# A change to a kernel

A Trainium2 kernel in raw Bass. Each change is traced through the code before it is run; then its result is given, and at the end why.

## The inputs

From the reference program:

~~~python
kernel_name = 'mk_xattn_seq_d4_seqx_r4_a7e5f8'
~~~

The reference program's inputs, by name, type and shape:

~~~text
x: float32 [16, 128, 256]
ctx_1024: float32 [16, 128, 256]
itok_BxS2_4_31999: int32 [16, 128]
ctxb_2048x64: float32 [16, 128, 64]
mask_BxSxS2_fk0: float32 [16, 128, 128]
L0_xattn_Wq: float32 [256, 256]
L0_xattn_bq: float32 [256]
L0_xattn_Wk: float32 [256, 256]
L0_xattn_bk: float32 [256]
L0_xattn_Wv: float32 [256, 256]
L0_xattn_bv: float32 [256]
L0_xattn_Wo: float32 [256, 256]
L0_xattn_bo: float32 [256]
L0_xattn_Wg: float32 [256, 256]
L0_xattn_bg: float32 [256]
L0_xattn_W1: float32 [1024, 256]
L0_xattn_b1: float32 [1024]
L0_xattn_W2: float32 [256, 1024]
L0_xattn_b2: float32 [256]
L0_xattn_g1: float32 [256]
L0_xattn_be1: float32 [256]
L0_xattn_g2: float32 [256]
L0_xattn_be2: float32 [256]
L1_xattn_norm1_w: float32 [256]
L1_xattn_norm1_b: float32 [256]
L1_xattn_norm2_w: float32 [256]
L1_xattn_norm2_b: float32 [256]
L1_xattn_norm3_w: float32 [256]
L1_xattn_norm3_b: float32 [256]
L1_xattn_gamma1: float32 [256]
L1_xattn_gamma2: float32 [256]
L1_xattn_fc1_w: float32 [4, 256]
L1_xattn_fc1_b: float32 [4]
L1_xattn_fc2_w: float32 [256, 4]
L1_xattn_fc2_b: float32 [256]
L2_xattn_Wq: float32 [256, 256]
L2_xattn_bq: float32 [256]
L2_xattn_Wk: float32 [256, 256]
L2_xattn_bk: float32 [256]
L2_xattn_Wv: float32 [256, 256]
L2_xattn_bv: float32 [256]
L2_xattn_W1: float32 [1024, 256]
L2_xattn_b1: float32 [1024]
L2_xattn_W2: float32 [256, 1024]
L2_xattn_b2: float32 [256]
L2_xattn_ln_g: float32 [256]
L2_xattn_ln_b: float32 [256]
L3_xattn_A: float32 [64, 64]
L3_xattn_Bmat: float32 [256, 64]
L3_xattn_Cmat: float32 [64, 256]
L3_xattn_W_in: float32 [256, 256]
L3_xattn_b_in: float32 [256]
L3_xattn_W_qkv: float32 [768, 256]
L3_xattn_b_qkv: float32 [768]
L3_xattn_W_o: float32 [256, 256]
L3_xattn_b_o: float32 [256]
L3_xattn_W_prog: float32 [256, 64]
L3_xattn_b_prog: float32 [256]
L3_xattn_g1: float32 [256]
L3_xattn_beta1: float32 [256]
L3_xattn_g2: float32 [256]
L3_xattn_beta2: float32 [256]
~~~

## The kernel

This version passes the check below. Parts that the changes do not touch are left out, as marked.

~~~python
from contextlib import ExitStack
import concourse.bass as bass
from concourse import mybir
ALU = mybir.AluOpType
ACT = mybir.ActivationFunctionType
AX = mybir.AxisListType
F32 = mybir.dt.float32
P = 128
B = 16
D = 256
DC = D // P
FF = 1024
FC = FF // P
PAIR = 2
NT = B // PAIR
PT = PAIR * P
SS = 64
PP = 64
EPS = 1e-5
NEG = -1e9
COLS = {}
_at = 0
# ... lines 23 to 29 left out
NCOL = _at
ROWS = {n: k for k, n in enumerate(["bo_bg", "L0_b2", "n2w", "n2b_all", "gamma2", "n3w", "L2_g", "L2_b_b2", "L3_bo",
                                    "b_prog", "bg", "gamma1", "n3b", "L2_b2"])}
KEPT = 10
TENSOR_ORDER = """
# ... lines 35 to 80 left out
VECTOR_ORDER = """
# ... lines 82 to 154 left out
SCALAR_ORDER = """
# ... lines 156 to 179 left out
GPSIMD_ORDER = """
# ... lines 181 to 205 left out
LOAD_ORDER = """
# ... lines 207 to 209 left out
def parse(order):
    words = [word.split(".") for word in order.split()]
    return [(at[0], int(at[1:]), tuple(int(x) if x.isdigit() else x for x in step)) for at, *step in words]
PROGRAM = {"p": parse(TENSOR_ORDER), "d": parse(VECTOR_ORDER), "a": parse(SCALAR_ORDER), "g": parse(GPSIMD_ORDER)}
LOADS = [(at[0], int(at[1])) for at in (word.split(".") for word in LOAD_ORDER.split())]
def program(engine):
    return PROGRAM[engine]
def count(engine, *kinds):
    return {x: n + 1 for n, x in enumerate(x for x in program(engine) if x[2][0] in kinds)}
W_BANKS, S_BANKS = 4, 4
PROBS, TURNED, NORMED, MOMENTS = 6, 6, 3, 4
LAYER = {"A": "L0", "B": "L2", "C": "L3"}
KEYS = {"A": "H", "B": "J", "C": "K"}
QUERIES = {"A": "H", "B": "B", "C": "C"}
ROUNDS = [x for x in program("p") if x[2][0] == "score" and x[0] in LAYER]
FILLS = [x for x in program("p") if x not in set(ROUNDS)]
FILL_AT = {x: n for n, x in enumerate(FILLS)}
EMPTIED = {e: {x: n for n, x in enumerate(program(e)) if x in FILL_AT} for e in "da"}
ROUND_AT = {x: n for n, x in enumerate(ROUNDS)}
QUADS = [(s, i, 4 * (step[1] if len(step) > 1 else 0) + j) for s, i, step in ROUNDS for j in range(4)]
QUAD_AT = {x: n for n, x in enumerate(QUADS)}
MAXED, RSUMMED = count("d", "max"), count("d", "rec")
EXPED = {x: n + 1 for n, x in enumerate(x for x in program("a") if x[2][0] == "exp" and x[0] != "M")}
WEIGHED = count("g", "nrm")
STATED, NORM_AT = count("d", "stat"), count("d", "norm")
RSTD = count("g", "rstd")
JOBS = ("xb", "x2b", "x3b", "crg", "skip", "x5b", "x6b", "x7b")
SUMMED = count("g", *JOBS)
NORMS = [x for x in program("d") if x[2][0] == "norm"]
def network(nc, a, out):
    with ExitStack() as ctx:
        def sb(name, shape, dt=F32):
            return ctx.enter_context(nc.sbuf_tensor(name, shape, dt))
        def bank(name):
            return ctx.enter_context(nc.psum_tensor(name, [P, 512], F32))
        def sem(name):
            return ctx.enter_context(nc.semaphore(name))
        def weight(name, k, n):
            return sb(name, [P, k, n])
        wq = {l: weight(f"{l}_wq", DC, D) for l in ("L0", "L2", "L3")}
        wk = {l: weight(f"{l}_wk", DC, D) for l in ("L0", "L2", "L3")}
# ... lines 251 to 260 left out
        a_t = sb("a_t", [SS, SS])
        w_last = sb("w_last", [P, D])
# ... lines 263 to 270 left out
        half = sb("half", [P, PAIR])
        mean_w = sb("mean_w", [P, 1])
        means = sb("means", [P, B])
        x_in = sb("x_in", [P, PAIR, D])
        c_in = sb("c_in", [P, PAIR, D])
        bias = sb("bias", [P, 2, PAIR, P])
        cT = sb("cT", [P, 2, DC, PT])
# ... lines 278 to 292 left out
        hidden = sb("hidden", [P, FC * PT])
# ... lines 294 to 302 left out
        probs = sb("probs", [P, PROBS * 4 * P])
        e_at = [probs[:, n * 4 * P:(n + 1) * 4 * P].rearrange("p (j k) -> p j k", j=4) for n in range(PROBS)]
        probsT = sb("probsT", [P, TURNED, 4, P])
        nmx, total, rtotal = (sb(n, [P, PROBS, 4]) for n in ("nmx", "total", "rtotal"))
        x7_all = sb("x7_all", [P, B, D])
        u_all = sb("u_all", [SS, P, B])
        w_in = x7_all[:, B - DC:B, :]
        rows_apart = x7_all[:, 0:len(ROWS) - KEPT, :]
        w_state = probs[0:SS, 0:P * B].rearrange("p (t b) -> p t b", b=B)
        prog = hidden[:, 0:B * PP].rearrange("p (b s) -> p b s", b=B)
        stT = hidden[:].rearrange("p (b t) -> p b t", b=B)
        s_bank = [bank(f"scores_bank_{n}") for n in range(S_BANKS)]
        w_bank = [bank(f"work_bank_{n}") for n in range(W_BANKS)]
        first_loaded, rows_loaded = sem("first_loaded"), sem("rows_loaded")
        l0_loaded, rest_loaded = sem("l0_loaded"), sem("rest_loaded")
        ct_loaded = [sem(f"ct_loaded_{n}") for n in range(2)]
        x_loaded, c_loaded, mask_loaded = sem("x_loaded"), sem("c_loaded"), sem("mask_loaded")
        prog_loaded, out_stored = sem("prog_loaded"), sem("out_stored")
        set_up, set_up_dve, set_up_pe = sem("set_up"), sem("set_up_dve"), sem("set_up_pe")
        rows_ready = sem("rows_ready")
        filled = sem("filled")
        drained = [sem(f"drained_{n}") for n in range(W_BANKS)]
        scored, maxed, exped = sem("scored"), sem("maxed"), sem("exped")
        rsummed, weighed = sem("rsummed"), sem("weighed")
        stated, rstd_ready, normed = sem("stated"), sem("rstd_ready"), sem("normed")
        summed, biased = sem("summed"), sem("biased")
        dve_link, pool_link, dve_waited = sem("dve_link"), sem("pool_link"), sem("dve_waited")
        stepped, silued = sem("stepped"), sem("silued")
        prog_meant, means_ready = sem("prog_meant"), sem("means_ready")
        states_ready, last_filled, last_added = sem("states_ready"), sem("last_filled"), sem("last_added")
        def rows_over(name):
            return rows[:, ROWS[name]:ROWS[name] + 1, :].broadcast_to([P, PAIR, D])
        def row(name):
            n = ROWS[name]
            return rows[:, n, :] if n < KEPT else rows_apart[:, n - KEPT, :]
        def col(name, c):
            return cols[:, COLS[name] + c:COLS[name] + c + 1]
        def by_batch(d):
            return d[:].rearrange("p (b n) -> p b n", b=PAIR)
        def x7(i):
            return x7_all[:, PAIR * i:PAIR * i + PAIR, :]
        def bank_of(s, i, *step):
            return w_bank[FILL_AT[s, i, step] % W_BANKS]
        def filled_at(s, i, *step):
            return filled, FILL_AT[s, i, step] + 1
        def done(s, i, *step):
            if step == ("ct",):
                return ct_loaded[i % 2], 16 * (i // 2) + 16
            n = FILL_AT[s, i, step]
            return drained[n % W_BANKS], n // W_BANKS + 1
        def emptied_last(fills):
            out = []
            for e in "da":
                mine = [x for x in fills if x in EMPTIED[e]]
                if mine:
                    s, i, step = max(mine, key=EMPTIED[e].get)
                    out.append(done(s, i, *step))
            return out
        def done_sem(s, i, step):
            return drained[FILL_AT[s, i, step] % W_BANKS]
        def scored_at(s, i, q):
            return scored, QUAD_AT[s, i, q] // 4 + 1
        def normed_at(i, s, key, b=PAIR - 1):
            return normed, (NORM_AT[s, i, ("norm", key)] - 1) * PAIR + b + 1
        def summed_at(s, i, job):
            return summed, SUMMED[s, i, (job,)]
        def norm_slot(s, i, key):
            return xn[:, (NORM_AT[s, i, ("norm", key)] - 1) % NORMED]
        def stat_slot(s, i, key):
            return (STATED[s, i, ("stat", key)] - 1) % MOMENTS
        def quad_slot(s, i, q):
            return QUAD_AT[s, i, q] % PROBS
        def turn_slot(s, i, q):
            return probsT[:, QUAD_AT[s, i, q] % TURNED]
        def turn_before(s, i, q):
            n = QUAD_AT[s, i, q] - PROBS
            return QUADS[n] if n >= 0 else None
        def heads_of(s, q):
            if s == "C":
                return [(2 * b + c, b, c, None) for b in range(PAIR) for c in range(DC)]
            return [(2 * c + e, q // 4, c, e) for c in range(DC) for e in range(2)]
        FIRST_LOADS = [(ident[:], a["ident"]), (cols[:], a["cols"]), (masks[:], a["masks"]),
                       (wq["L0"][:], a["L0_wq"]), (wv["L0"][:], a["L0_wv"]), (wk["L0"][:], a["L0_wk"])]
        ROW_LOADS = [(rows[:].rearrange("p r d -> p (r d)"), a["rows"][:, 0:KEPT * D].broadcast_to([P, KEPT * D])),
# ... lines 387 to 391 left out
        REST_LOADS = [(w_in, a["L3_w_in"]), (bmat[:], a["L3_bmat"]), (causal[:], a["causal"]), (a_t[:], a["a_t"]),
                      (wk["L2"][:], a["L2_wk"]), (wv["L2"][:], a["L2_wv"]), (wk["L3"][:], a["L3_wk"]),
                      (wv["L3"][:], a["L3_wv"]),
                      (wq["L2"][:], a["L2_wq"]), (w1["L2"][:], a["L2_w1"]), (w2["L2"][:], a["L2_w2"]),
                      (wq["L3"][:], a["L3_wq"]), (wo["L3"][:], a["L3_wo"]), (w_last[0:SS, :], a["cmat"]),
                      (w_last[SS:P, :], a["wprog"])]
        block = ctx.enter_context(nc.Block())
        @block.sync
        def _(sp):
            def load_x(i):
                sp.dma_start(x_in[:], a["x"][bass.ds(i * PAIR, PAIR)].rearrange("b s d -> s b d"))\
                    .then_inc(x_loaded, 16)
            def load_c(i):
                sp.dma_start(c_in[:], a["ctx"][bass.ds(i * PAIR, PAIR)].rearrange("b s d -> s b d"))\
                    .then_inc(c_loaded, 16)
            def load_ct(i):
                sp.dma_start(cT[:, i % 2].rearrange("p c (b t) -> p (c b) t", b=PAIR), a["ctxT"][i])\
                    .then_inc(ct_loaded[i % 2], 16)
            def load_mask(i):
                sp.dma_start(bias[:, i % 2], a["mask"][bass.ds(i * PAIR, PAIR)].rearrange("b q k -> q b k"))\
                    .then_inc(mask_loaded, 16)
            load_x(0)
            for t, src in FIRST_LOADS:
                sp.dma_start(t, src).then_inc(first_loaded, 16)
            load_c(0)
            load_mask(0)
            load_ct(0)
            for t, src in ROW_LOADS:
                sp.dma_start(t, src).then_inc(rows_loaded, 16)
            for t, src in L0_LOADS:
                sp.dma_start(t, src).then_inc(l0_loaded, 16)
            for t, src in REST_LOADS:
                sp.dma_start(t, src).then_inc(rest_loaded, 16)
            for what, i in LOADS:
                if what == "mask":
                    sp.wait_ge(biased, i)
                    if i > 1:
                        sp.wait_ge(maxed, max(MAXED["A", i - 2, ("max", q)] for q in range(8)))
                    load_mask(i)
                elif what == "c":
                    sp.wait_ge(*normed_at(i - 1, "G", "c"))
                    load_c(i)
                elif what == "t":
                    if i > 1:
                        sp.wait_ge(filled, max(FILL_AT["A", i - 2, ("out",)], FILL_AT["J", i - 2, ("k",)],
                                               FILL_AT["J", i - 2, ("v",)]) + 1)
                    load_ct(i)
                else:
                    sp.wait_ge(*normed_at(i - 1, "H", "x"))
                    sp.wait_ge(*summed_at("A", i - 1, "xb"))
                    load_x(i)
            sp.wait_ge(*done("C", NT - 1, "drive"))
            sp.dma_start(prog, a["prog"].rearrange("b s k -> s b k")).then_inc(prog_loaded, 16)
            for j in range(NT):
                sp.wait_ge(last_added, j + 1)
                sp.dma_start(out[bass.ds(j * PAIR, PAIR)].rearrange("b s d -> s b d"), x7(j)).then_inc(out_stored, 16)
            sp.wait_ge(out_stored, 16 * NT)
        @block.tensor
        def _(pe):
            waited = {}
            def ready(of, n):
                if waited.get(of.name, 0) < n:
                    waited[of.name] = n
                    pe.wait_ge(of, n)
            def open_bank(s, i, step):
                n = FILL_AT[s, i, step]
                if n >= W_BANKS:
                    ready(drained[n % W_BANKS], n // W_BANKS)
                return w_bank[n % W_BANKS]
            def flip(s, i, step):
                key = step[1]
                if key == "x4":
                    ready(*done("M", i, "self"))
                    src = x4[:, i % 2]
                elif key == "o":
                    for at in emptied_last([("B", i, ("mix", b)) for b in range(PAIR)]):
                        ready(*at)
                else:
                    src = norm_slot(s, i, "c" if key == "cn" else key)
                d = open_bank(s, i, step)
                for b in range(PAIR):
                    if key not in ("x4", "o"):
                        ready(*normed_at(i, s, "c" if key == "cn" else key, b))
                    for c in range(DC):
                        if key == "o":
                            mm = nc.tensor.transpose(d[:, b * D + c * P:b * D + c * P + P],
                                                     qT["B"][:, c, b * P:b * P + P], ident[:])
                        else:
                            mm = nc.tensor.transpose(d[:, c * PT + b * P:c * PT + b * P + P],
                                                     src[:, b, c * P:c * P + P], ident[:])
                mm.then_inc(filled, 1)
            def project(s, i, step, w, xT, m0=0):
                d = open_bank(s, i, step)
                for m in range(2):
                    for k in range(DC):
                        mm = nc.tensor.matmul(d[:, m * PT:m * PT + PT], w[:, k, (m0 + m) * P:(m0 + m) * P + P],
                                              xT[:, k, :], start=(k == 0), stop=(k == DC - 1))
                mm.then_inc(filled, 1)
            def project_rows(s, i, step, *terms):
                d = open_bank(s, i, step)
                for b in range(PAIR):
                    todo = [(xT[:, k, b * P:b * P + P], w[:, k, :]) for xT, w in terms for k in range(w.shape[1])]
                    for n, (xT, w) in enumerate(todo):
                        mm = nc.tensor.matmul(d[:, b * D:b * D + D], xT, w, start=(n == 0), stop=(n == len(todo) - 1))
                mm.then_inc(filled, 1)
            def scores(s, i, step):
# ... lines 498 to 502 left out
                        ready(exped, EXPED[t, j, ("exp", last)])
                    else:
                        ready(maxed, MAXED[t, j, ("max", last)])
                ready(*done(KEYS[s], i, "k"))
                ready(*done(QUERIES[s], i, "q"))
                if s == "C":
                    for b in range(PAIR):
# ... lines 510 to 513 left out
                                mm = nc.tensor.matmul(s_bank[g][:, at:at + P], qT["C"][of, c, b * P:b * P + P],
                                                      k3T[of, c, b * P:b * P + P], start=True, stop=True)
# ... lines 516 to 524 left out
            def mix(s, i, step):
# ... lines 526 to 542 left out
                mm.then_inc(filled, 1)
            pe.wait_ge(first_loaded, 16 * len(FIRST_LOADS))
            loaded = {"l0": False, "rest": False}
            def need(what):
                if not loaded[what]:
                    loaded[what] = True
                    if what == "l0":
                        pe.wait_ge(l0_loaded, 16 * len(L0_LOADS))
                    else:
                        pe.wait_ge(rest_loaded, 16 * len(REST_LOADS))
            def drive_weight():
                need("rest")
                d = s_bank[0]
                for m in range(DC):
                    for k in range(DC):
                        nc.tensor.matmul(d[:, m * SS:m * SS + SS], w_in[:, k, m * P:m * P + P], bmat[:, k, :],
                                         start=(k == 0), stop=(k == DC - 1))
                for k in range(DC):
                    mm = nc.tensor.matmul(d[0:SS, 128:129], bmat[:, k, :], col("L3_bin", k),
                                          start=(k == 0), stop=(k == DC - 1))
                mm.then_inc(set_up_pe, 1)
            for s, i, step in program("p"):
                kind, key = step[0], step[1] if len(step) > 1 else None
                if s in "JBKC":
                    need("rest")
                if kind == "flip":
                    flip(s, i, step)
                elif kind == "q":
                    ready(*done(s, i, "flip", {"H": "x", "B": "x4", "C": "x6"}[s]))
# ... lines 572 to 591 left out
                elif kind == "score" and s in LAYER:
                    if (s, i) == ("B", 0) and key == 0:
                        t, j, before = ROUNDS[ROUND_AT[s, i, step] - 1]
                        ready(maxed, MAXED[t, j, ("max", 4 * before[1] + 3)])
                        drive_weight()
                        pe.wait_ge(set_up_dve, 2)
                    scores(s, i, step)
                elif kind == "score":
# ... lines 600 to 665 left out
                        mm = nc.tensor.matmul(d[0:SS, 0:PT], w_drive[:, k, :], actT["C"][:, k, :],
                                              start=(k == 0), stop=(k == DC - 1))
                    mm.then_inc(filled, 1)
            pe.wait_ge(*done("C", NT - 1, "drive"))
            for n in range(4):
                lo = 32 * n - 1 if n else 0
                dst = s_bank[n][0:SS, 0:512] if n else s_bank[n][0:SS, B:512]
                mm = nc.tensor.matmul(dst, a_t[:], u_all[:, lo:32 * n + 31, :], start=True, stop=(n == 0),
                                      skip_group_check=True)
            for t in range(1, P):
                if t == 2:
                    for w in range(W_BANKS):
                        pe.wait_ge(drained[w], len(range(w, len(FILLS), W_BANKS)))
                    pe.wait_ge(prog_loaded, 16)
                    for b in range(B):
                        means_mm = nc.tensor.matmul(w_bank[3][SS:P, b:b + 1], prog[:, b, :], mean_w[:], start=True,
                                                    stop=True)
                    means_mm.then_inc(prog_meant, 1)
                if t > 1:
                    pe.wait_ge(silued, t - 1)
                    mm = nc.tensor.matmul(s_bank[t // 32][0:SS, (t % 32) * B:(t % 32) * B + B], a_t[:],
                                          w_state[:, t - 1, :], start=False, stop=True, skip_group_check=True)
                mm.then_inc(stepped, 1)
            pe.wait_ge(means_ready, 2)
            for n in range(NT):
                pe.wait_ge(states_ready, n // 2 + 1)
                if n >= 3:
                    pe.wait_ge(last_added, n - 2)
                for b in range(PAIR):
                    mm = nc.tensor.matmul(w_bank[n % 3][:, b * D:b * D + D], stT[:, PAIR * n + b, :], w_last[:],
                                          start=True, stop=True)
                mm.then_inc(last_filled, 1)
        @block.gpsimd
        def _(pool):
            nc.gpsimd.memset(half[:], -0.5)
            nc.gpsimd.memset(mean_w[:], 1.0 / P)
            nc.gpsimd.memset(h4[:], 1.0).then_inc(set_up, 1)
            nc.gpsimd.memset(vpad["A"][:], 0.0).then_inc(set_up, 1)
            nc.gpsimd.memset(vpad["B"][:], 0.0).then_inc(set_up, 1)
            def add(out, a0, a1, op=ALU.add):
                return nc.gpsimd.tensor_tensor(out, a0, a1, op)
            def combine_rows():
                pool.wait_ge(rows_loaded, 16 * len(ROW_LOADS))
                add(row("bo_bg"), row("bo_bg"), row("bg"))
                add(row("L2_b_b2"), row("L2_b_b2"), row("L2_b2"))
                add(row("gamma1"), row("gamma1"), row("gamma2"), ALU.mult).then_inc(rows_ready, 1)
                pool.wait_ge(rows_ready, 1)
                add(row("n3w"), row("n3w"), row("gamma1"), ALU.mult)
                add(row("n3b"), row("n3b"), row("gamma1"), ALU.mult).then_inc(rows_ready, 1)
                pool.wait_ge(rows_ready, 2)
                add(row("n2b_all"), row("n2b_all"), row("n3b")).then_inc(rows_ready, 1)
                pool.wait_ge(rows_ready, 3)
            links = 0
            def link(ins, links):
                ins.then_inc(pool_link, 1)
                pool.wait_ge(pool_link, links)
            for s, i, step in program("g"):
# ... lines 723 to 729 left out
                elif kind == "nrm":
# ... lines 731 to 733 left out
                    else:
                        e, r, n = e_at[quad_slot(s, i, key)], rtotal[:, quad_slot(s, i, key)], 4
                    add(e, e, r.unsqueeze(2).broadcast_to([P, n, P]), ALU.mult).then_inc(weighed, 1)
                elif kind == "xb":
                    pool.wait_ge(x_loaded, i * 16 + 16)
# ... lines 739 to 774 left out
        def _(dve):
            def norm_io(s, i, key):
                return {"x": (x_in[:], None), "c": (c_in[:], None), "x2": (cur["A"][:], ("A", i, "out")),
                        "x3": (cur["A"][:], ("A", i, "ffn2")), "cr": (cr[:], ("M", i, "cross")),
                        "x5": (cur["B"][:], ("B", i, "flip", "o")), "x6": (cur["B"][:], ("B", i, "ffn2")),
                        "x7": (x7(i), ("C", i, "out"))}[key]
            def link(ins, links):
                ins.then_inc(dve_link, 1)
                dve.wait_ge(dve_link, links)
# ... lines 784 to 797 left out
            def maximum(s, i, q):
                slot = quad_slot(s, i, q)
                dve.wait_ge(*scored_at(s, i, q))
                before = turn_before(s, i, q)
                if before:
                    t, j, of = before
                    dve.wait_ge(*filled_at(t, j, "turn", of))
                d = s_bank[q % 4]
                if s == "C":
                    return nc.vector.tensor_reduce(nmx[:, slot, :], d[:].rearrange("p (j k) -> p j k", j=4),
                                                   AX.X, ALU.max, negate=True)
                if s == "A" and q == 0:
                    dve.wait_ge(biased, i + 1)
                dve.sem_inc(dve_waited, 1)
                for j in range(4):
                    more = bias[:, i % 2, q // 4, :] if s == "A" else causal[:]
                    ins = nc.vector.tensor_tensor_reduce(out=e_at[slot][:, j, :], in0=d[:, j * P:j * P + P], in1=more,
                                                         scale=-1.0, scalar=3.0e38, op0=ALU.add, op1=ALU.min,
                                                         accum_out=nmx[:, slot, j:j + 1])
                return ins
# ... lines 818 to 832 left out
            for s, i, step in program("d"):
# ... lines 834 to 863 left out
                elif kind == "flip" and key == "o":
                    if i:
                        dve.wait_ge(*summed_at("C", i - 1, "x6b"))
                    nc.vector.tensor_tensor(cur["B"][:], by_batch(d), x4[:, i % 2], ALU.add).then_inc(free, 1)
                elif kind == "flip":
                    g, b = {"x": ("L0_g1", "L0_be1"), "x2": ("L0_g2", "L0_be2"), "x3": ("L1_n2w", "L1_n2b"),
# ... lines 870 to 882 left out
                elif kind == "max" and s == "M":
                    dve.wait_ge(*filled_at("M", i, "score", key))
                    d = bank_of("M", i, "score", key)
                    nc.vector.tensor_reduce(m_nmx[:], d[:, 0:PT].rearrange("p (j k) -> p j k", j=PAIR),
                                            AX.X, ALU.max, negate=True).then_inc(maxed, 1)
                elif kind == "max":
                    if (s, i, key) == ("B", 0, 0):
                        dve.wait_ge(set_up_pe, 1)
                        nc.vector.tensor_copy(w_drive[:], s_bank[0][:, 0:DC * SS].rearrange("p (m s) -> p m s", m=DC))
                        nc.vector.tensor_copy(b_drive[:], s_bank[0][0:SS, 128:129]).then_inc(set_up_dve, 1)
                    maximum(s, i, key).then_inc(maxed, 1)
                elif kind == "rec":
                    if s == "M":
                        dve.wait_ge(*done("M", i, "score", key))
                    else:
                        dve.wait_ge(exped, EXPED[s, i, ("exp", key)])
                    if s == "M":
                        ins = nc.vector.reciprocal(m_rtotal[:], m_total[:])
# ... lines 901 to 907 left out
                elif kind == "turn":
                    n = QUAD_AT[s, i, key]
                    if n >= TURNED:
                        t, j, before = QUADS[n - TURNED]
                        dve.wait_ge(*filled_at(t, j, "mix", *(() if t == "C" else (before // 4,))))
                    nc.vector.tensor_copy(turn_slot(s, i, key), d[:].rearrange("p (j k) -> p j k", j=4))\
                        .then_inc(free, 1)
# ... lines 915 to 918 left out
                        ins = nc.vector.tensor_tensor(qT["C"][:], d[:].rearrange("p (c t) -> p c t", c=DC), bv, ALU.add)
# ... lines 920 to 924 left out
                elif kind in ("out", "ffn2"):
                    job, to, more = {("out", "A"): ("xb", cur["A"][:], res["A"]),
                                     ("ffn2", "A"): ("x2b", cur["A"][:], res["A"]),
                                     ("ffn2", "B"): ("x5b", cur["B"][:], res["B"]),
                                     ("out", "C"): ("x6b", x7(i), res["C"])}[kind, s]
                    dve.wait_ge(*summed_at(s, i, job))
                    nc.vector.tensor_tensor(to, by_batch(d), more[:], ALU.add).then_inc(free, 1)
                elif kind == "ffn1":
                    for m in range(2):
# ... lines 934 to 937 left out
                elif kind == "self":
                    dve.wait_ge(*summed_at("M", i, "skip"))
                    nc.vector.tensor_tensor(x4[:, i % 2], by_batch(d), res["M"][:], ALU.add).then_inc(free, 1)
                elif kind == "drive":
                    nc.vector.tensor_scalar(u_all[:, :, bass.ds(i * PAIR, PAIR)],
                                            d[0:SS, 0:PT].rearrange("p (b t) -> p t b", b=PAIR), b_drive[:], None,
                                            ALU.add).then_inc(free, 1)
            dve.wait_ge(prog_meant, 1)
            nc.vector.tensor_copy(means[SS:P, :], w_bank[3][SS:P, 0:B]).then_inc(means_ready, 1)
            dve.wait_ge(means_ready, 1)
            nc.vector.tensor_copy(stT[SS:P, :, :], means[SS:P, :].unsqueeze(2).broadcast_to([SS, B, P]))\
                .then_inc(means_ready, 1)
            part = P // 4
            for t0 in range(0, P, part):
                dve.wait_ge(silued, t0 + part - 1)
                n = 4 if t0 == P - part else B
                for b in range(0, B, n):
                    ins = nc.vector.tensor_tensor(stT[0:SS, b:b + n, t0:t0 + part],
                                                  w_state[:, t0:t0 + part, b:b + n].rearrange("p t b -> p b t"),
                                                  u_all[:, t0:t0 + part, b:b + n].rearrange("p t b -> p b t"), ALU.add)
                    if n == 4:
                        ins.then_inc(states_ready, 1)
            dve.wait_ge(*summed_at("C", NT - 1, "x7b"))
            for n in range(NT):
                dve.wait_ge(last_filled, n + 1)
                nc.vector.tensor_tensor(x7(n), by_batch(w_bank[n % 3]), x7(n), ALU.add).then_inc(last_added, 1)
        @block.scalar
        def _(act):
            act.wait_ge(first_loaded, 16 * len(FIRST_LOADS))
            act.wait_ge(set_up_dve, 1)
            act.wait_ge(set_up, 3)
            for s, i, step in program("a"):
                kind, key = step[0], step[1] if len(step) > 1 else None
                if (s, i, step) in FILL_AT:
                    act.wait_ge(*filled_at(s, i, *step))
                    d = bank_of(s, i, *step)
                    free = done_sem(s, i, step)
                if kind == "exp" and s == "M":
                    act.wait_ge(maxed, MAXED["M", i, ("max", key)])
                    d = bank_of("M", i, "score", key)
                    for j in range(PAIR):
# ... lines 979 to 981 left out
                elif kind == "exp":
                    act.wait_ge(maxed, MAXED[s, i, ("max", key)])
                    slot = quad_slot(s, i, key)
                    for j in range(4):
                        src = s_bank[key % 4][:, j * P:j * P + P] if s == "C" else e_at[slot][:, j, :]
                        ins = nc.scalar.activation(e_at[slot][:, j, :], src, ACT.Exp, bias=nmx[:, slot, j:j + 1],
                                                   scale=1.0 if s == "C" else -1.0, accum_out=total[:, slot, j:j + 1])
                    ins.then_inc(exped, 1)
                elif kind == "mix":
                    nc.scalar.activation(h4[0:4, :], d[0:4, 0:PT], ACT.Gelu, bias=fc1_b[:]).then_inc(free, 1)
# ... lines 992 to 1022 left out
                elif kind == "v":
                    nc.scalar.copy(v3[:], by_batch(d)).then_inc(free, 1)
                elif kind == "turn":
                    n = QUAD_AT[s, i, key]
                    if n >= TURNED:
                        t, j, before = QUADS[n - TURNED]
                        act.wait_ge(*filled_at(t, j, "mix", *(() if t == "C" else (before // 4,))))
                    nc.scalar.copy(turn_slot(s, i, key), d[:].rearrange("p (j k) -> p j k", j=4)).then_inc(free, 1)
                elif kind == "cross":
                    nc.scalar.copy(cr[:], by_batch(d)).then_inc(free, 1)
                elif kind == "ffn1" and s == "A":
                    for m in range(2):
# ... lines 1035 to 1041 left out
                        ins = nc.scalar.activation(hT[:, k, :], d[:, m * PT:m * PT + PT], ACT.Gelu,
                                                   bias=col("L2_b1", k))
                    ins.then_inc(free, 1)
            act.wait_ge(stepped, 1)
            nc.scalar.mul(w_state[:, 0, :], u_all[:, 0, :], 0.0)
            for t in range(1, P):
                act.wait_ge(stepped, t)
                nc.scalar.activation(w_state[:, t, :], s_bank[t // 32][0:SS, (t % 32) * B:(t % 32) * B + B], ACT.Silu)\
                    .then_inc(silued, 1)
def _columns(inputs):
    import numpy as np
    n = lambda k: np.asarray(inputs[k])
    bqkv = n("L3_xattn_b_qkv")
    vecs = {"L0_g1": n("L0_xattn_g1"), "L0_be1": n("L0_xattn_be1"), "L0_bq": n("L0_xattn_bq"),
            "L0_bk": n("L0_xattn_bk"), "L0_bv": n("L0_xattn_bv"), "L0_g2": n("L0_xattn_g2"),
            "L0_be2": n("L0_xattn_be2"), "L0_b1": n("L0_xattn_b1"), "L1_n1w": n("L1_xattn_norm1_w"),
            "L1_n1b": n("L1_xattn_norm1_b"), "L1_n2w": n("L1_xattn_norm2_w"), "L1_n2b": n("L1_xattn_norm2_b"),
            "L1_n3w": n("L1_xattn_norm3_w"), "L1_n3b": n("L1_xattn_norm3_b"), "L2_bq": n("L2_xattn_bq"),
            "L2_bk": n("L2_xattn_bk"), "L2_bv": n("L2_xattn_bv"), "L2_b1": n("L2_xattn_b1"),
            "L2_g": n("L2_xattn_ln_g"), "L2_b": n("L2_xattn_ln_b"), "L3_g1": n("L3_xattn_g1"),
            "L3_be1": n("L3_xattn_beta1"), "L3_bq": bqkv[0:D], "L3_bk": bqkv[D:2 * D], "L3_bv": bqkv[2 * D:3 * D],
            "L3_g2": n("L3_xattn_g2"), "L3_be2": n("L3_xattn_beta2"), "L3_bin": n("L3_xattn_b_in")}
    return np.ascontiguousarray(np.concatenate([vecs[k].reshape(-1, P).T for k in COLS], axis=1))
# ... lines 1065 to 1067 left out
    def lhs(w):
        return np.ascontiguousarray(w.T.reshape(-1, P, w.shape[0]).transpose(1, 0, 2))
    def rhs(w):
        return np.ascontiguousarray(w.reshape(-1, P, w.shape[1]).transpose(1, 0, 2))
# ... lines 1072 to 1076 left out
    part = np.arange(P)
# ... lines 1078 to 1099 left out
def kernel(**inputs):
    import numpy as _np
    import concourse.bacc as _bacc
    from concourse.bass_utils import run_bass_kernel_spmd as _run
    nc = _bacc.Bacc("TRN2", target_bir_lowering=False, num_devices=1)
    arrays = {f"in_{k}": v for k, v in _arrays(inputs).items()}
    a = {k[3:]: nc.dram_tensor(k, v.shape, mybir.dt.from_np(v.dtype), kind="ExternalInput").ap()
         for k, v in arrays.items()}
    out = nc.dram_tensor("out_0", (B, P, D), F32, kind="ExternalOutput").ap()
    network(nc, a, out)
    r = _run(nc, [arrays], core_ids=[0])
    return r.results[0]["out_0"]
~~~

## The check

Each version is built for the chip and then run in the instruction-level simulator with its race detector on. The run must end, and the outputs must be finite and agree with the reference within bounds. A version can fail by a data race, a semaphore race, a deadlock, NaN or inf, wrong values, a read of memory that it has not written, or a refusal by the build. The simulator fills memory that was never written with NaN and refuses most reads of bytes that still belong to an earlier tile.

## Change 1, to the kernel above

~~~diff
--- before.py
+++ after.py
@@ -236,6 +236,12 @@
 JOBS = ("xb", "x2b", "x3b", "crg", "skip", "x5b", "x6b", "x7b")
 SUMMED = count("g", *JOBS)
 NORMS = [x for x in program("d") if x[2][0] == "norm"]
+FIRST, SECOND = 64, 32
+FIRST_FROM, SECOND_FROM = 67, 100
+OCCUPIED = {("C", NT - 1, ("flip", "x6")): 14, ("C", NT - 1, ("q",)): 3, ("C", NT - 1, ("turn", 0)): 14,
+            ("C", NT - 1, ("turn", 1)): 2, ("C", NT - 1, ("turn", 2)): 2, ("C", NT - 1, ("turn", 3)): 2,
+            ("C", NT - 1, ("mix",)): 2, ("C", NT - 1, ("out",)): 2, ("C", NT - 1, ("flip", "x7")): 14,
+            ("C", NT - 1, ("drive",)): 4}
 def network(nc, a, out):
     with ExitStack() as ctx:
         def sb(name, shape, dt=F32):
@@ -271,6 +277,7 @@
         half = sb("half", [P, PAIR])
         mean_w = sb("mean_w", [P, 1])
         means = sb("means", [P, B])
+        zero = sb("zero", [SS, B])
         x_in = sb("x_in", [P, PAIR, D])
         c_in = sb("c_in", [P, PAIR, D])
         bias = sb("bias", [P, 2, PAIR, P])
@@ -303,13 +310,14 @@
         probs = sb("probs", [P, PROBS * 4 * P])
         e_at = [probs[:, n * 4 * P:(n + 1) * 4 * P].rearrange("p (j k) -> p j k", j=4) for n in range(PROBS)]
         probsT = sb("probsT", [P, TURNED, 4, P])
+        late = probsT[:, 0:2].rearrange("p r j k -> p (r j k)").rearrange("p (g d) -> p g d", g=4)
         nmx, total, rtotal = (sb(n, [P, PROBS, 4]) for n in ("nmx", "total", "rtotal"))
         x7_all = sb("x7_all", [P, B, D])
         u_all = sb("u_all", [SS, P, B])
         w_in = x7_all[:, B - DC:B, :]
         rows_apart = x7_all[:, 0:len(ROWS) - KEPT, :]
         w_state = probs[0:SS, 0:P * B].rearrange("p (t b) -> p t b", b=B)
-        prog = hidden[:, 0:B * PP].rearrange("p (b s) -> p b s", b=B)
+        prog = x7_all[:, B // 2:B // 2 + 4, :].rearrange("p r d -> p (r d)").rearrange("p (b s) -> p b s", b=B)
         stT = hidden[:].rearrange("p (b t) -> p b t", b=B)
         s_bank = [bank(f"scores_bank_{n}") for n in range(S_BANKS)]
         w_bank = [bank(f"work_bank_{n}") for n in range(W_BANKS)]
@@ -317,7 +325,7 @@
         l0_loaded, rest_loaded = sem("l0_loaded"), sem("rest_loaded")
         ct_loaded = [sem(f"ct_loaded_{n}") for n in range(2)]
         x_loaded, c_loaded, mask_loaded = sem("x_loaded"), sem("c_loaded"), sem("mask_loaded")
-        prog_loaded, out_stored = sem("prog_loaded"), sem("out_stored")
+        out_stored = sem("out_stored")
         set_up, set_up_dve, set_up_pe = sem("set_up"), sem("set_up_dve"), sem("set_up_pe")
         rows_ready = sem("rows_ready")
         filled = sem("filled")
@@ -328,7 +336,7 @@
         summed, biased = sem("summed"), sem("biased")
         dve_link, pool_link, dve_waited = sem("dve_link"), sem("pool_link"), sem("dve_waited")
         stepped, silued = sem("stepped"), sem("silued")
-        prog_meant, means_ready = sem("prog_meant"), sem("means_ready")
+        late_moved, late_filled, late_added = sem("late_moved"), sem("late_filled"), sem("late_added")
         states_ready, last_filled, last_added = sem("states_ready"), sem("last_filled"), sem("last_added")
         def rows_over(name):
             return rows[:, ROWS[name]:ROWS[name] + 1, :].broadcast_to([P, PAIR, D])
@@ -394,7 +402,7 @@
                       (wv["L3"][:], a["L3_wv"]),
                       (wq["L2"][:], a["L2_wq"]), (w1["L2"][:], a["L2_w1"]), (w2["L2"][:], a["L2_w2"]),
                       (wq["L3"][:], a["L3_wq"]), (wo["L3"][:], a["L3_wo"]), (w_last[0:SS, :], a["cmat"]),
-                      (w_last[SS:P, :], a["wprog"])]
+                      (w_last[SS:P, :], a["wprog"]), (prog, a["prog"].rearrange("b s k -> s b k"))]
         block = ctx.enter_context(nc.Block())
         @block.sync
         def _(sp):
@@ -440,12 +448,20 @@
                     sp.wait_ge(*normed_at(i - 1, "H", "x"))
                     sp.wait_ge(*summed_at("A", i - 1, "xb"))
                     load_x(i)
-            sp.wait_ge(*done("C", NT - 1, "drive"))
-            sp.dma_start(prog, a["prog"].rearrange("b s k -> s b k")).then_inc(prog_loaded, 16)
-            for j in range(NT):
-                sp.wait_ge(last_added, j + 1)
-                sp.dma_start(out[bass.ds(j * PAIR, PAIR)].rearrange("b s d -> s b d"), x7(j)).then_inc(out_stored, 16)
-            sp.wait_ge(out_stored, 16 * NT)
+            sp.wait_ge(*summed_at("C", NT - 1, "x7b"))
+            for j in range(4):
+                sp.dma_start(late[32 * j:32 * j + 32, :, :],
+                             x7_all[FIRST + SECOND:P, :, :].rearrange("p (g j) d -> p g j d", j=4)[:, :, j, :])\
+                    .then_inc(late_moved, 16)
+            for n in range(2 * NT):
+                sp.wait_ge(last_added, n + 1)
+                i, of = n % NT, slice(0, FIRST) if n < NT else slice(FIRST, FIRST + SECOND)
+                sp.dma_start(out[bass.ds(i * PAIR, PAIR), of].rearrange("b s d -> s b d"), x7(i)[of]).then_inc(out_stored, 16)
+            for j in (0, 1):
+                sp.wait_ge(late_added, 2)
+                sp.dma_start(out[:, FIRST + SECOND:P].rearrange("(g j) s d -> j s g d", j=4)[j], late[32 * j:32 * j + 32])\
+                    .then_inc(out_stored, 16)
+            sp.wait_ge(out_stored, 16 * (2 * NT + 4))
         @block.tensor
         def _(pe):
             waited = {}
@@ -458,6 +474,10 @@
                 if n >= W_BANKS:
                     ready(drained[n % W_BANKS], n // W_BANKS)
                 return w_bank[n % W_BANKS]
+            def occupy(d, n, columns=P):
+                for _ in range(n):
+                    nc.tensor.matmul(d[0:32, 0:columns], wq["L0"][:, 0, 0:32], wk["L0"][:, 0, 0:columns], start=True,
+                                     stop=True, skip_group_check=True)
             def flip(s, i, step):
                 key = step[1]
                 if key == "x4":
@@ -503,6 +523,8 @@
                         ready(exped, EXPED[t, j, ("exp", last)])
                     else:
                         ready(maxed, MAXED[t, j, ("max", last)])
+                if (s, i) == ("C", NT - 1):
+                    occupy(s_bank[0], 3)
                 ready(*done(KEYS[s], i, "k"))
                 ready(*done(QUERIES[s], i, "q"))
                 if s == "C":
@@ -560,11 +582,15 @@
                 for k in range(DC):
                     mm = nc.tensor.matmul(d[0:SS, 128:129], bmat[:, k, :], col("L3_bin", k),
                                           start=(k == 0), stop=(k == DC - 1))
+                for b in range(B):
+                    mm = nc.tensor.matmul(d[SS:P, 2 * P + b:2 * P + b + 1], prog[:, b, :], mean_w[:], start=True, stop=True)
                 mm.then_inc(set_up_pe, 1)
             for s, i, step in program("p"):
                 kind, key = step[0], step[1] if len(step) > 1 else None
                 if s in "JBKC":
                     need("rest")
+                if (s, i, step) in OCCUPIED:
+                    occupy(open_bank(s, i, step), OCCUPIED[s, i, step])
                 if kind == "flip":
                     flip(s, i, step)
                 elif kind == "q":
@@ -666,38 +692,57 @@
                         mm = nc.tensor.matmul(d[0:SS, 0:PT], w_drive[:, k, :], actT["C"][:, k, :],
                                               start=(k == 0), stop=(k == DC - 1))
                     mm.then_inc(filled, 1)
-            pe.wait_ge(*done("C", NT - 1, "drive"))
-            for n in range(4):
+            def from_u(n):
                 lo = 32 * n - 1 if n else 0
                 dst = s_bank[n][0:SS, 0:512] if n else s_bank[n][0:SS, B:512]
-                mm = nc.tensor.matmul(dst, a_t[:], u_all[:, lo:32 * n + 31, :], start=True, stop=(n == 0),
-                                      skip_group_check=True)
+                return nc.tensor.matmul(dst, a_t[:], u_all[:, lo:32 * n + 31, :], start=True, stop=(n == 0),
+                                        skip_group_check=True)
+            def last_part(k):
+                n, b, lo = k // 4, k // 2 % B, (k % 2) * P
+                of = slice(0, FIRST) if n < NT else slice(FIRST, FIRST + SECOND)
+                if k % 4 == 0:
+                    if n % NT == 0:
+                        pe.wait_ge(states_ready, 2 + n // NT)
+                    if n < W_BANKS:
+                        pe.wait_ge(drained[n], len(range(n, len(FILLS), W_BANKS)))
+                    else:
+                        pe.wait_ge(last_added, n - W_BANKS + 1)
+                at = (b % PAIR) * D + lo
+                mm = nc.tensor.matmul(w_bank[n % W_BANKS][of, at:at + P], stT[:, b, of], w_last[:, lo:lo + P],
+                                      start=True, stop=True)
+                if k % 4 == 3:
+                    mm.then_inc(last_filled, 1)
+            ready(exped, EXPED["C", NT - 1, ("exp", 3)])
+            occupy(s_bank[3], 4)
+            pe.wait_ge(*done("C", NT - 1, "drive"))
+            mm = from_u(0)
+            part = 0
             for t in range(1, P):
-                if t == 2:
-                    for w in range(W_BANKS):
-                        pe.wait_ge(drained[w], len(range(w, len(FILLS), W_BANKS)))
-                    pe.wait_ge(prog_loaded, 16)
-                    for b in range(B):
-                        means_mm = nc.tensor.matmul(w_bank[3][SS:P, b:b + 1], prog[:, b, :], mean_w[:], start=True,
-                                                    stop=True)
-                    means_mm.then_inc(prog_meant, 1)
                 if t > 1:
                     pe.wait_ge(silued, t - 1)
                     mm = nc.tensor.matmul(s_bank[t // 32][0:SS, (t % 32) * B:(t % 32) * B + B], a_t[:],
                                           w_state[:, t - 1, :], start=False, stop=True, skip_group_check=True)
                 mm.then_inc(stepped, 1)
-            pe.wait_ge(means_ready, 2)
-            for n in range(NT):
-                pe.wait_ge(states_ready, n // 2 + 1)
-                if n >= 3:
-                    pe.wait_ge(last_added, n - 2)
-                for b in range(PAIR):
-                    mm = nc.tensor.matmul(w_bank[n % 3][:, b * D:b * D + D], stT[:, PAIR * n + b, :], w_last[:],
-                                          start=True, stop=True)
-                mm.then_inc(last_filled, 1)
+                if t in (8, 40, 72):
+                    from_u(t // 32 + 1)
+                elif t < FIRST_FROM:
+                    occupy(s_bank[3], 1, P + 16)
+                if t >= (FIRST_FROM if part < 2 * B else SECOND_FROM) and t != 72:
+                    last_part(part)
+                    part += 1
+            pe.wait_ge(states_ready, 5)
+            for g in range(4):
+                for j in range(4):
+                    mm = nc.tensor.matmul(s_bank[g // 2][32 * j:32 * j + 32, (g % 2) * D:(g % 2) * D + D],
+                                          stT[:, 4 * g + j, FIRST + SECOND:P], w_last[:], start=True, stop=True)
+                if g % 2:
+                    mm.then_inc(late_filled, 1)
+            for k in range(part, 4 * B):
+                last_part(k)
         @block.gpsimd
         def _(pool):
             nc.gpsimd.memset(half[:], -0.5)
+            nc.gpsimd.memset(zero[:], 0.0)
             nc.gpsimd.memset(mean_w[:], 1.0 / P)
             nc.gpsimd.memset(h4[:], 1.0).then_inc(set_up, 1)
             nc.gpsimd.memset(vpad["A"][:], 0.0).then_inc(set_up, 1)
@@ -889,6 +934,7 @@
                     if (s, i, key) == ("B", 0, 0):
                         dve.wait_ge(set_up_pe, 1)
                         nc.vector.tensor_copy(w_drive[:], s_bank[0][:, 0:DC * SS].rearrange("p (m s) -> p m s", m=DC))
+                        nc.vector.tensor_copy(means[SS:P, :], s_bank[0][SS:P, 2 * P:2 * P + B])
                         nc.vector.tensor_copy(b_drive[:], s_bank[0][0:SS, 128:129]).then_inc(set_up_dve, 1)
                     maximum(s, i, key).then_inc(maxed, 1)
                 elif kind == "rec":
@@ -942,25 +988,40 @@
                     nc.vector.tensor_scalar(u_all[:, :, bass.ds(i * PAIR, PAIR)],
                                             d[0:SS, 0:PT].rearrange("p (b t) -> p t b", b=PAIR), b_drive[:], None,
                                             ALU.add).then_inc(free, 1)
-            dve.wait_ge(prog_meant, 1)
-            nc.vector.tensor_copy(means[SS:P, :], w_bank[3][SS:P, 0:B]).then_inc(means_ready, 1)
-            dve.wait_ge(means_ready, 1)
-            nc.vector.tensor_copy(stT[SS:P, :, :], means[SS:P, :].unsqueeze(2).broadcast_to([SS, B, P]))\
-                .then_inc(means_ready, 1)
-            part = P // 4
-            for t0 in range(0, P, part):
-                dve.wait_ge(silued, t0 + part - 1)
-                n = 4 if t0 == P - part else B
-                for b in range(0, B, n):
-                    ins = nc.vector.tensor_tensor(stT[0:SS, b:b + n, t0:t0 + part],
-                                                  w_state[:, t0:t0 + part, b:b + n].rearrange("p t b -> p b t"),
-                                                  u_all[:, t0:t0 + part, b:b + n].rearrange("p t b -> p b t"), ALU.add)
-                    if n == 4:
-                        ins.then_inc(states_ready, 1)
-            dve.wait_ge(*summed_at("C", NT - 1, "x7b"))
-            for n in range(NT):
+            dve.wait_ge(*filled_at("B", NT - 1, "ffn2"))
+            nc.vector.tensor_copy(stT[SS:P, :, :], means[SS:P, :].unsqueeze(2).broadcast_to([SS, B, P]))
+            def states(t0, t1):
+                dve.wait_ge(silued, max(t1 - 1, 1))
+                nc.vector.tensor_tensor(stT[0:SS, :, t0:t1], w_state[:, t0:t1, :].rearrange("p t b -> p b t"),
+                                        u_all[:, t0:t1, :].rearrange("p t b -> p b t"), ALU.add).then_inc(states_ready, 1)
+            def add_last(n):
                 dve.wait_ge(last_filled, n + 1)
-                nc.vector.tensor_tensor(x7(n), by_batch(w_bank[n % 3]), x7(n), ALU.add).then_inc(last_added, 1)
+                if n == 0:
+                    dve.wait_ge(*summed_at("C", NT - 1, "x7b"))
+                of = slice(0, FIRST) if n < NT else slice(FIRST, FIRST + SECOND)
+                nc.vector.tensor_tensor(x7(n % NT)[of], by_batch(w_bank[n % W_BANKS])[of], x7(n % NT)[of], ALU.add)\
+                    .then_inc(last_added, 1)
+            def add_late(k):
+                dve.wait_ge(late_filled, k + 1)
+                if k == 0:
+                    dve.wait_ge(late_moved, 16 * 4)
+                nc.vector.tensor_tensor(late[:, 2 * k:2 * k + 2, :], by_batch(s_bank[k]), late[:, 2 * k:2 * k + 2, :],
+                                        ALU.add).then_inc(late_added, 1)
+            states(0, 32)
+            states(32, FIRST)
+            for n in range(NT - 1):
+                add_last(n)
+            states(FIRST, FIRST + SECOND)
+            before_end = (P - SECOND_FROM) // 4
+            for n in range(NT - 1, NT + before_end - 1):
+                add_last(n)
+            states(FIRST + SECOND, P - 1)
+            states(P - 1, P)
+            add_last(NT + before_end - 1)
+            for k in range(2):
+                add_late(k)
+            for n in range(NT + before_end, 2 * NT):
+                add_last(n)
         @block.scalar
         def _(act):
             act.wait_ge(first_loaded, 16 * len(FIRST_LOADS))
@@ -1042,12 +1103,16 @@
                         ins = nc.scalar.activation(hT[:, k, :], d[:, m * PT:m * PT + PT], ACT.Gelu,
                                                    bias=col("L2_b1", k))
                     ins.then_inc(free, 1)
-            act.wait_ge(stepped, 1)
-            nc.scalar.mul(w_state[:, 0, :], u_all[:, 0, :], 0.0)
+            act.wait_ge(*filled_at("C", NT - 1, "out"))
+            nc.scalar.activation(w_state[:, 0, :], zero[:], ACT.Silu)
             for t in range(1, P):
                 act.wait_ge(stepped, t)
                 nc.scalar.activation(w_state[:, t, :], s_bank[t // 32][0:SS, (t % 32) * B:(t % 32) * B + B], ACT.Silu)\
                     .then_inc(silued, 1)
+            for j in (2, 3):
+                act.wait_ge(late_added, 2)
+                nc.scalar.dma_start(out[:, FIRST + SECOND:P].rearrange("(g j) s d -> j s g d", j=4)[j],
+                                    late[32 * j:32 * j + 32]).then_inc(out_stored, 16)
 def _columns(inputs):
     import numpy as np
     n = lambda k: np.asarray(inputs[k])
~~~

### Trace

**1. Hunks in order.**
- New constants FIRST=64, SECOND=32, FIRST_FROM=67, SECOND_FROM=100, and the OCCUPIED table for C, i=7.
- New `zero` [64,16].
- `late` aliases probsT slots 0 and 1. `prog` moves from `hidden` to x7_all rows 8:12.
- Semaphores `prog_loaded`, `prog_meant`, `means_ready` leave. `late_moved`, `late_filled`, `late_added` arrive.
- `prog` load joins REST_LOADS.
- sync: four moves into `late`, 16 stores, two late stores, final wait 16·20.
- tensor: `occupy`, means inside `drive_weight`, `from_u`, `last_part`, late matmuls.
- gpsimd: memset of `zero`.
- vector: `means` copy at B0, `states`, `add_last`, `add_late`.
- scalar: earlier w_state[0], two DMAs.

**2. `prog` in x7_all.** Rows 8:12 hold 4·256=1024 words, which is 16·64. `rows_apart` has 14−10=4 rows (0:4), and `w_in` is 14:16, so none overlap. x7(4) and x7(5) use rows 8:12, first written by DVE at C,4,out. Could that precede the read? `drive_weight` calls `need("rest")`, whose count is `16 * len(REST_LOADS)`, reads prog, and increments `set_up_pe` on its last matmul. DVE waits `set_up_pe` at B,0 max, long before C,4. Closed.

**3. Means in s_bank[0].** Outputs go to partitions 64:128, columns 256:272; earlier groups used columns 0:128 and 128. All those groups have stopped. Per the Trainium skill's PSUM page, a starting matmul clears written-bits over the bank and quadrants but not data, so the earlier results remain. DVE copies w_drive, means, b_drive in queue order; only b_drive increments `set_up_dve`. PE waits for 2 before reusing the bank. `mean_w` is memset before the three `set_up` increments, which ACT waits for before any of its drains, and PE at B0 follows those drains. The later DVE read of `means` is reached through `set_up_dve`, PE, then `filled` of B,7,ffn2. Ordered.

**4. stT upper half.** stT shares `hidden`. The removed waits were `prog_meant` and `means_ready`. The replacement is `filled_at("B", NT - 1, "ffn2")`, whose PE completion covers the last read of hidden activations, since C shows no ffn steps. PE reads stT only after `states_ready` 2, incremented by later DVE instructions. Closed.

**5. occupy.** Operands are wq and wk of L0, in FIRST_LOADS and waited by PE; stationary 128×32, moving at most 144 of 256 columns. In OCCUPIED steps `open_bank` waits `drained` first. Does junk survive in a bank read later? Flips and turns write all 512 columns by transpose, q starts at k=0 over all columns, and drive starts over 0:PT. `mix` is partly left out and out's branch is not printed; nothing shown suggests they rely on earlier bank contents. In `scores`, occupy follows `ready(exped...)` or `ready(maxed...)` for the previous round. Part of that is left out, but the two printed waits release banks. For s_bank[3], `exp 3` of C,7 is awaited, and that follows its max. Loop occupies end at t=66; ACT first reads bank 3 at t=96, and `from_u(3)` at t=72 starts over all 512 columns. No residue there.

**6. Recurrence.** from_u(0) before t=1, from_u(1) at t=8, from_u(2) at 40, from_u(3) at 72, needed at 32, 64, 96. u_all is complete after `done("C", 7, "drive")`. ACT reads bank t//32 only, and those writes go to the next bank. w_state[0]=Silu(0)=0, read from `zero`, set on Pool before `set_up` 3. Its destination is probs slot 0; C,7,out on PE follows every turn that reads probs. Sound.

**7. last_part by hand.** t=67..71 give parts 0..4; 72 is skipped; t=73..99 give 5..31; t=100..127 give 32..59; 60..63 after the loop. For k=0: n=0, b=0, lo=0. For k=32: n=8, b=0, rows 64:96. For k=63: n=15, b=15, lo=128.
- n=0 waits `states_ready` 2, which needs silued 63; satisfied near t=64.
- n=4 (k=16, t=84) waits last_added 1; add_last(0) needs k=3, issued at t=70.
- n=8 (t=100) waits states_ready 3. DVE first needs add_last(6), filled at k=27, t=95, then silued 95. Both exist by t=100.
- n=12 (t=116) waits last_added 9, from k=35 at t=103.
Banks: n%4 reused only after last_added n−3, so PE and DVE never share one. n<4 waits for the total drained count.

**8. DVE tail.** before_end=7. Order: states 32, 64; add 0..6; states 96; add 7..13; states 127, 128; add 14; late 0, 1; add 15. add_last(13) needs k=55, t=123. states_ready reaches 5 after silued 127; ACT t=127 needs stepped 127, incremented before last_part(59). PE then waits 5, fills late, then part 60 waits last_added 12. No cycle appears. Columns 64:96 of stT are written while PE reads 0:64: disjoint bytes.

**9. late.** The moves wait x7b of C,7; that follows C,7,out, hence the final mixes reading probsT. The x7b branch is left out, but it was the old gate for adding into x7. Move j puts batch 4g+j at partitions 32j, slot g. Matmuls write s_bank[g//2] partitions 32j, columns (g%2)·256; add_late(k) pairs g=2k and 2k+1. The store view `(g j) s d -> j s g d` matches. Is output start 96 legal? The Trainium skill's TensorE page allows 0/32/64/96 column tiles, and its PSUM page lets column tiles share a bank. s_bank[0] and s_bank[1] were last read by ACT before t=64. late_moved is awaited at its full 64.

**10. Stores.** 16 + 2 from sync + 2 from scalar = 20, equal to 2·8+4. Only the full total is awaited, so different increments cannot substitute. Stores touch x7 partitions 0:64 then 64:96, each after its own last_added; the late move reads 96:128, which add_last never writes. `add_last`'s operands start at 0 or 64, both inputs alike.

**11. Space.** `zero` adds 64 bytes per partition; the total cannot be formed from the printed lines.

**12. Weighing.** No fault is established. The riskiest access is the early prog load over x7 rows 8:12, closed by `need("rest")` with `set_up_pe`; next is PE reading stT while DVE extends it, closed by `states_ready`. Remaining doubt lies in unseen mix lines and builder checks. The expectation is a pass.

Verdict before the run: it passes the check (chance of passing: 82 in 100).

### Result

The version passed the check. It also gave the right result on a Trainium2 chip.

## Why change 1 passed

A near version deadlocked:

~~~text
DeadlockException: Deadlock detected!
simulate(): machine quiescent with 5 timeline(s) still parked — deadlock:
  Core 0: SP is stuck at I-10241 (UnconditionalBranch, just after kernel.py:462): out_stored (Sem109) is 288 and must be >= 320. Everything found on this core that adds to it has run; SP I-196 (DMACopy, kernel.py:462) is the last in program order.
  Core 0: DVE is stuck at I-10251 (EventSemaphore, just after kernel.py:1002): barrier_Pool_Activation_PE_DVE_SP_release (Sem97) is 0 and must be >= 1. PL I-10256 (EventSemaphore) would add 4, but comes 1 instruction after I-10255, where PL is stuck.
[cut]
~~~

From that version to this one:

~~~diff
--- before.py
+++ after.py
@@ -1110,4 +1110,8 @@
                 nc.scalar.activation(w_state[:, t, :], s_bank[t // 32][0:SS, (t % 32) * B:(t % 32) * B + B], ACT.Silu)\
                     .then_inc(silued, 1)
+            for j in (2, 3):
+                act.wait_ge(late_added, 2)
+                nc.scalar.dma_start(out[:, FIRST + SECOND:P].rearrange("(g j) s d -> j s g d", j=4)[j],
+                                    late[32 * j:32 * j + 32]).then_inc(out_stored, 16)
 def _columns(inputs):
     import numpy as np
~~~

Sync ends on `sp.wait_ge(out_stored, 16 * (2 * NT + 4))`, 16·20 = 320. Sync issues only part of that: sixteen stores from `for n in range(2 * NT)` and two from `for j in (0, 1)`, 18·16 = 288. The remaining 32 come from scalar's `for j in (2, 3)`, whose `nc.scalar.dma_start` calls end in `.then_inc(out_stored, 16)`. Those also write late rows j = 2 and 3 to `out`.

The near version lacks exactly that loop. Its message says `out_stored (Sem109) is 288 and must be >= 320` and that everything adding to it has run: two missing stores of 16. DVE is parked on a barrier release that has to come through Pool, itself stuck; that the barrier is the block's end, held by sync, is likely.

The rule comes from the code and the message: a wait holds for ever if the increments issued sum below it. The Trainium skill's DMA page adds that only the full count shows that all data landed, so 320 covers both queues. Scalar's stores cannot block: `late_added` reaches 2 through `add_late(0)` and `add_late(1)`, gated by `late_filled` and `late_moved` at 64, and nothing on that path waits for `out_stored`.

The trace in hindsight. The forecast was right. Step 10 decided it: 16 + 2 + 2 = 20 stores against 2·8+4, which is the sum the near version misses by two. Step 8's order, with before_end = 7 and part 59 at t = 127, recounts correctly.



Steps 5, 6 and 9 lean in part on unprinted lines: the mix and out branches, the instruction orders and the `x7b` branch. The result settles those doubts for the simulator, with the space total of step 11 and the start partition 96 in step 9. The right result on a chip, stated separately, covers the output there.

To carry over. When output stores are split over two issuing queues that share one completion semaphore, count the DMAs each queue issues, times 16, against the final wait. Then check that the second queue's own waits do not depend on that total.
